# A change to a kernel

A Trainium2 kernel in Tile. Each change is traced through the code before it is run; then its result is given, and at the end why.

## The inputs

From the reference program:

~~~python
kernel_name = 'mk_gnn_preln_d1_gnn_r8_674e66'
~~~

The reference program's inputs, by name, type and shape:

~~~text
x: float32 [6250, 128]
src: int32 [200000]
dst: int32 [200000]
edge_attr_4: float32 [200000, 4]
L0_gnn_t_emb: float32 [512]
L0_gnn_c1_w1: float32 [260, 128]
L0_gnn_c1_b1: float32 [128]
L0_gnn_c1_g: float32 [128]
L0_gnn_c1_bt: float32 [128]
L0_gnn_c1_w2: float32 [128, 128]
L0_gnn_c1_b2: float32 [128]
L0_gnn_c2_w1: float32 [260, 128]
L0_gnn_c2_b1: float32 [128]
L0_gnn_c2_g: float32 [128]
L0_gnn_c2_bt: float32 [128]
L0_gnn_c2_w2: float32 [128, 128]
L0_gnn_c2_b2: float32 [128]
L0_gnn_tm_w: float32 [512, 128]
L0_gnn_tm_b: float32 [128]
L0_gnn_n1_g: float32 [128]
L0_gnn_n1_b: float32 [128]
L0_gnn_n2_g: float32 [128]
L0_gnn_n2_b: float32 [128]
L0_gnn_qw: float32 [128, 128]
L0_gnn_qb: float32 [128]
L0_gnn_kw: float32 [128, 128]
L0_gnn_kb: float32 [128]
L0_gnn_vw: float32 [128, 128]
L0_gnn_vb: float32 [128]
L0_gnn_ew: float32 [4, 8]
L0_gnn_eb: float32 [8]
L0_gnn_ow: float32 [128, 128]
L0_gnn_ob: float32 [128]
L0_gnn_an_g: float32 [128]
L0_gnn_an_b: float32 [128]
~~~

## The kernel

This version passes the check below. Parts that the changes do not touch are left out, as marked.

~~~python
from contextlib import ExitStack
import concourse.bass as bass
import concourse.tile as tile
from concourse import mybir, bass_isa
from concourse.masks import make_identity
from concourse._compat import with_exitstack
FP = mybir.dt.float32
BF = mybir.dt.bfloat16
I32 = mybir.dt.int32
AF = mybir.ActivationFunctionType
ALU = mybir.AluOpType
AX = mybir.AxisListType
DVE = mybir.EngineType.DVE
SP = mybir.EngineType.SP
ORDERED = (DVE, SP, mybir.EngineType.Activation, mybir.EngineType.PE)
STOP = object()
PSUM = bass.MemoryType.PSUM
DRAM = bass.MemoryType.DRAM
P = 128
D = 128
H = 8
HD = 16
NT = 1
CH = NT * P
TPC = 8
EPC = TPC * P
G = 8
GC = 2
BN = 4
LG = 2
WN = 112
SOON = 24
KE = 5
KW = WN + KE
DB = D + H
PITCH = D + 4
VK = H * (HD + 1)
KV = 2 * D
EPS = 1e-5
BIG = 1e30
PAD_DST = 1 << 20
@with_exitstack
def kernel_body(ctx: ExitStack, tc: tile.TileContext, x, src, dst, eat, w, out):
    nc = tc.nc
    N = x.shape[0]
    EI = src.shape[1]
    NCH = -(-EI // TPC)
    EW = NCH * TPC
    NW = -(-N // P)
    FULL = N // P
    TAIL = N - FULL * P
    const = ctx.enter_context(tc.tile_pool(name="const", bufs=1))
    tab = ctx.enter_context(tc.tile_pool(name="tab", bufs=1))
    dram = ctx.enter_context(tc.tile_pool(name="dram", bufs=1, space=DRAM))
    gpc = ctx.enter_context(ExitStack())
    gp_conv = gpc.enter_context(tc.tile_pool(name="gpc", bufs=4))
    hpc = gpc.enter_context(tc.tile_pool(name="hpc", bufs=1))
    h0 = hpc.tile([P, NW, D], FP, name="h0")
    def by_chunk(t):
        return t.rearrange("p (c t) -> p c t", t=TPC)
    ident = const.tile([P, P], FP, name="ident")
    make_identity(nc, ident)
    iota_i = hpc.tile([P, P], I32, name="iota_i")
    nc.gpsimd.iota(iota_i, pattern=[[1, P]], base=0, channel_multiplier=0)
    iota_pi = const.tile([P, 1], I32, name="iota_pi")
    nc.gpsimd.iota(iota_pi, pattern=[[1, 1]], base=0, channel_multiplier=1)
    iota_j = const.tile([P, P], FP, name="iota_j")
    iota_p = const.tile([P, 1], FP, name="iota_p")
    eps_t = const.tile([P, 1], FP, name="eps_t")
# ... lines 70 to 72 left out
    minus_p = const.tile([P, 1], FP, name="minus_p")
    nc.vector.tensor_scalar(minus_p, iota_p, -1.0, None, ALU.mult)
    src_i = const.tile([P, EW], I32, name="src_i")
    wab = {i: hpc.tile([P, 2 * D], FP, name=f"wab_{i}") for i in (1, 2)}
    def load_wab(i):
        for j in range(2):
            nc.sync.dma_start(out=wab[i][:, j * D:(j + 1) * D], in_=w[f"c{i}_w1"][j * D:(j + 1) * D, :])
    def centre(pool, t, n):
        mean = pool.tile([P, 2 * H], FP, name="mean")
        np_ = t.shape[0]
        nc.vector.tensor_reduce(mean[:np_, :n], t.rearrange("p (g c) -> p g c", c=HD), AX.X, ALU.add)
        nc.vector.scalar_tensor_tensor(
            t.rearrange("p (g c) -> p g c", c=HD), mean[:np_, :n, None].to_broadcast([np_, n, HD]),
            -1.0 / HD, t.rearrange("p (g c) -> p g c", c=HD), ALU.mult, ALU.add)
    rows = {}
    def load_row(queue, name):
        v = w[name]
        rows[name] = const.tile([P, D], FP, name=f"r_{name}")
        queue.dma_start(
            out=rows[name], in_=bass.AP(tensor=v.tensor, offset=v.offset, ap=[[0, P], [1, D]]))
    def attribute_rows(pool, i):
        t = pool.tile([5, D], FP, name="wcb")
        nc.sync.dma_start(out=t[0:4, :], in_=w[f"c{i}_w1"][2 * D:2 * D + 4, :])
        nc.sync.dma_start(out=t[4:5, :], in_=w[f"c{i}_b1"][None, :])
        return t
    flat = tab.tile([P, (NW + 1) * VK], FP, name="flat")
    U = flat[:, :(NW + 1) * PITCH].rearrange("p (w c) -> p w c", c=PITCH)
    T = flat.rearrange("p (w h c) -> p w h c", h=H, c=HD + 1)
    cnt = tab.tile([P, 2, NW], FP, name="cnt")
    M = tab.tile([P, NW + 1, H], FP, name="M")
    kf = tab.tile([P, 1], FP, name="kf")
    h2_d = dram.tile([NW * P, D], FP, name="h2_d")
    a_d = {i: dram.tile([(NW + 1) * P, D], FP, name=f"a_d{i}") for i in (1, 2, 3)}
    b_d = {i: dram.tile([NW * P, D], FP, name=f"b_d{i}") for i in (1, 2)}
    kv_d = dram.tile([NW * P, KV], FP, name="kv_d")
    wc_d = {i: dram.tile([KE, D], FP, name=f"wc_d{i}") for i in (1, 2)}
    web_d = dram.tile([KE, DB], FP, name="web_d")
    dwl_d = dram.tile([P, EW], FP, name="dwl_d")
    dmod_d = dram.tile([P, EW], FP, name="dmod_d")
    rel_d = dram.tile([EW, P], FP, name="rel_d")
    nbs_d = dram.tile([EW, P], BF, name="nbs_d")
    nbe_d = dram.tile([EW, P], BF, name="nbe_d")
    dm0 = const.tile([P, EW], BF, name="dm0")
    ef = const.tile([P, EW], BF, name="ef")
    mask = const.tile([P, 2, NCH], FP, name="mask")
    nm2 = const.tile([P, 2, NCH], FP, name="nm2")
    lo_i = const.tile([P, NCH], I32, name="lo_i")
    w0_i = const.tile([P, NCH], I32, name="w0_i")
    w0_f = const.tile([P, NCH], FP, name="w0_f")
    trips_i = const.tile([1, NCH], I32, name="trips_i")
    nout_i = const.tile([1, 1], I32, name="nout_i")
    NWD = max(0, (NW - 8) // BN * BN)
    fix_i = {i: const.tile([1, 2], I32, name=f"fix_i{i}") for i in (1, 3)}
    def by_node(table_d, wi, m):
        return table_d[wi * P:(wi + m) * P, :].rearrange("(w p) c -> p w c", p=P)
    def to_rows(t, d_, scale, ps, sb, k, queue):
        m = min(4 * P, EW - k)
        full = m // P
# ... lines 131 to 145 left out
    with tc.tile_pool(name="node0", bufs=1) as np_, tc.tile_pool(name="prep", bufs=1) as pp, \
            tc.tile_pool(name="rot", bufs=3) as rt, tc.tile_pool(name="rows", bufs=2) as rp, \
            tc.tile_pool(name="ps_t", bufs=3, space=PSUM) as pst, \
            tc.tile_pool(name="ps_o", bufs=4, space=PSUM) as pso:
        A = h0
        if TAIL:
            nc.vector.memset(A[:, FULL, :], 0.0)
        d_i = pp.tile([P, EW], I32, name="d_i")
        prev_i = pp.tile([P, EW], I32, name="prev_i")
        step = 8
        def load_x(a, eng):
            b = min(a + step, FULL)
            if b > a:
                eng.dma_start(out=A[:, a:b, :], in_=x[a * P:b * P, :].rearrange("(w p) c -> p w c", p=P))
# ... lines 160 to 183 left out
        zeros = np_.tile([P, D], FP, name="zeros")
# ... lines 185 to 187 left out
        st0 = np_.tile([P, 3, NW], FP, name="st0")
        keep = {}
        for a in range(0, NW, 4):
# ... lines 191 to 196 left out
            sq = rt.tile([P, 4, D], FP, name="sq0")
# ... lines 198 to 203 left out
            tp = pst.tile([P, 4, P], FP, name="tp")
            for i in range(m):
                nc.tensor.transpose(tp[:, i, :], A[:, a + i, :], ident)
            tT = np_.tile([P, 4, P], FP, name=f"tT{a}")
            nc.scalar.copy(tT[:, :m, :], tp[:, :m, :])
            o = pso.tile([P, 4, P], FP, name="o")
            for i in range(m):
                nc.tensor.matmul(o[:, i, :], lhsT=tT[:, i, :], rhs=wab[1][:, D:], start=True, stop=True)
            b = rt.tile([P, 4, D], FP, name="b0")
# ... lines 213 to 215 left out
        d_f = pp.tile([P, EW], FP, name="d_f")
        nc.vector.tensor_copy(d_f, d_i)
        red = pp.tile([P, 2, NCH], FP, name="red")
        redm = pp.tile([P, 2, NCH], FP, name="redm")
        tmp = pp.tile([P, EW], FP, name="tmp")
        not_first = pp.tile([P, 1], FP, name="not_first")
# ... lines 222 to 229 left out
        for a, (m, tT) in keep.items():
            o = pso.tile([P, 4, P], FP, name="o")
            for i in range(m):
                nc.tensor.matmul(o[:, i, :], lhsT=tT[:, i, :], rhs=wab[1][:, :D], start=True, stop=True)
            b = rt.tile([P, 4, D], FP, name="a0")
            nc.scalar.copy(b[:, :m, :], o[:, :m, :])
            last = nc.sync.dma_start(out=by_node(a_d[1], a, m), in_=b[:, :m, :])
        low = pp.tile([P, NCH], FP, name="low")
        nc.vector.tensor_scalar(low, redm[:, 0, :], -1.0, None, ALU.mult)
        good = pp.tile([P, NCH], FP, name="good")
        nc.vector.tensor_scalar(good, redm[:, 1, :], 0.5, None, ALU.is_lt)
        rel = pp.tile([P, EW], FP, name="rel")
        nc.vector.tensor_tensor(
            by_chunk(rel), by_chunk(d_f), low[:, :, None].to_broadcast([P, NCH, TPC]), ALU.subtract)
        main = pp.tile([P, EW], FP, name="main")
# ... lines 245 to 249 left out
        for k in range(0, EW, 4 * P):
            for _ in to_rows(rel, rel_d, 1.0, pst.tile([P, 4, P], FP, name="tp"),
                             rp.tile([P, 4, P], FP, name="sb"), k, nc.scalar):
# ... lines 253 to 256 left out
        lm_i = pp.tile([P, NCH], I32, name="lm_i")
        nc.vector.tensor_scalar(lm_i, lo_i, P - 1, None, ALU.bitwise_and)
        lm = pp.tile([P, NCH], FP, name="lm")
# ... lines 260 to 262 left out
        dm_i = pp.tile([P, EW], I32, name="dm_i")
# ... lines 264 to 267 left out
    NPK = 3
    pk = [const.tile([P, DB], FP, name=f"pk{j}") for j in range(NPK)]
    for t in pk:
        nc.vector.memset(t, 0.0)
    temb = hpc.tile([P, D], FP, name="temb")
    squares = {n: const.tile([P, D], FP, name=f"w_{n}") for n in ("c1_w2", "c2_w2", "ow")}
    qkv_t = const.tile([P, 3, D], FP, name="qkv_t")
    def spread(i):
        sizes, n = ([1, 1, 4, 6], G) if i == 3 else ([GC] + [1] * 4, GC)
        rest, out = NCH, []
        while rest:
            out.insert(0, min(rest, sizes.pop(0) if sizes else n))
            rest -= out[0]
        return out
    def steps_of(i):
        ends, due, n = {}, {}, 0
        for m in spread(i):
            ends[n + m] = list(range(n, n + m))
            due.setdefault(n + m + (i == 3 or n < NCH - SOON), []).extend(ends[n + m])
            n += m
        waiting, todo, left = [], [], NCH
        while left:
            n = len(todo)
            waiting += due.get(n, ())
            steps = min([m for m in due if m > n], default=n + 1) - n
            k = -(-len(waiting) // steps)
            todo.append(waiting[:k])
            waiting = waiting[k:]
            left -= k
        return ends, todo
    def plan_batches(i):
        ends, todo = steps_of(i)
        out, done = [], 0
        for n, now in enumerate(todo):
            done += len(now)
            if n % 8 == (4 if i == 3 else 1) and n > (40 if i == 3 else 80) and n + 6 < NCH \
                    and (i == 3 or n + 5 in ends):
                out.append((n, max(done - 3, 0)))
        return out if NWD else []
    plans = {1: plan_batches(1), 3: plan_batches(3)}
    plans[2] = plans[1]
    at_i = {i: const.tile([1, max(len(plans[i]), 1)], I32, name=f"at_i{i}") for i in (1, 3)}
    for i in (1, 3):
        plans[i] = plan_batches(i)
    def deferred(dp, ps):
        def tiles(*names):
            return [dp.tile([P, EW], t, name=n) for n, t in names]
        i1, i2, f1, f2 = tiles(("i1", I32), ("i2", I32), ("f1", FP), ("f2", BF))
        def batches():
            later = dp.tile([1, NCH + 1], FP, name="later")
            zero = dp.tile([1, NCH], FP, name="zero")
# ... lines 319 to 324 left out
            for i in (1, 3):
# ... lines 326 to 329 left out
                row = dp.tile([1, NCH], FP, name="brow")
# ... lines 331 to 334 left out
                row2 = dp.tile([1, NCH], FP, name="brow2")
# ... lines 336 to 340 left out
        def to_mend():
            for i in (1, 3):
                t = dp.tile([1, 2], FP, name="mend")
                q = dp.tile([1, 1], I32, name="mend_i")
# ... lines 345 to 353 left out
        last = {i: dp.tile([1, 1], FP, name=f"last{i}") for i in (1, 3)}
        most = dp.tile([1, 1], FP, name="most")
        red = dp.tile([P, NCH], FP, name="redd")
        is_end = dp.tile([P, 2], FP, name="is_end")
        row = dp.tile([1, 4, NCH], FP, name="row")
        hi_i = dp.tile([1, NCH], I32, name="hi_i")
        def bank():
            return ps.tile([P, 4, P], FP, name="nd", tag="nd")
        def as_row(t, to):
            for k in range(0, NCH, P):
# ... lines 364 to 367 left out
                col = dp.tile([P, 1], FP, name="col")
# ... lines 369 to 375 left out
        def in_rows(t, d_):
            for k in range(0, EW, 4 * P):
                yield from to_rows(t, d_, -BIG, bank(), dp.tile([P, 4, P], BF, name="sbd"), k, nc.sync)
        def weights():
# ... lines 380 to 389 left out
            web = dp.tile([5, DB], FP, name="web")
# ... lines 391 to 407 left out
        def time():
            TD = w["t_emb"].shape[0]
            KT = TD // P
            te = dp.tile([P, KT], FP, name="te")
            nc.sync.dma_start(out=te, in_=w["t_emb"].rearrange("(k p) -> p k", p=P))
            tmw = dp.tile([P, KT, D], FP, name="tmw")
# ... lines 414 to 417 left out
            teb = dp.tile([P, KT, P], FP, name="teb")
# ... lines 419 to 498 left out
    WHY = "a window of the table, by the prep above"
    def value(t, c, engine, top):
        return nc.values_load(t[0:1, c:c + 1] if isinstance(c, int) else t[0:1, bass.ds(c, 1)],
                              engines=[engine], min_val=0, max_val=top,
                              skip_runtime_bounds_check_because=WHY)
    class Chunk:
        oh = None
    def load_group(c, pools):
        n = min(LG, NCH - c)
        m = min(n * TPC, EI - c * TPC)
        t = pools["ohT"].tile([P, LG, EPC], FP, name="ohT")
        f = t.rearrange("p c e -> p (c e)")
        nc.sync.dma_start(
            out=f[:WN, :m * P],
            in_=rel_d[c * TPC:c * TPC + m, :].rearrange("t p -> (t p)")[None, :].to_broadcast([WN, m * P]))
        nc.sync.dma_start(out=f[WN:KW, :m * P], in_=eat[:, c * EPC:c * EPC + m * P])
        pools[c // LG] = t
# ... lines 516 to 518 left out
        k.nt = min(TPC, EI - c * TPC)
        at = slice(c * TPC, c * TPC + k.nt)
        k.src, k.dm = src_i[:, at], dm0[:, at]
# ... lines 522 to 524 left out
        first = value(lo_i, c, SP, N - 1)
# ... lines 526 to 531 left out
    def compared(k):
        nc.scalar.activation(k.ohT[:WN, :], k.ohT[:WN, :], AF.Square, bias=minus_p[:WN])
        nc.scalar.activation(k.ohT[:WN, :], k.ohT[:WN, :], AF.Relu, bias=1.0, scale=-4.0)
    def gather(k, g, table_d):
        for t in range(k.nt):
            nc.gpsimd.indirect_dma_start(
                out=g[:, t, :table_d.shape[1]], out_offset=None, in_=table_d,
                in_offset=bass.IndirectOffsetOnAxis(ap=k.src[:, t:t + 1], axis=0))
    def onehot(k, pools, iota):
        k.oh = pools["oh"].tile([P, TPC, P], FP, name="oh")
        return nc.vector.tensor_tensor(
            k.oh[:, :k.nt, :], iota[:, None, :].to_broadcast([P, k.nt, P]),
            k.dm[:, :, None].to_broadcast([P, k.nt, P]), ALU.is_equal)
    def mend(i, body, pools, batch):
        why = "a count of loops, by the prep above"
        some = nc.values_load(fix_i[i][0:1, 0:1], min_val=0, max_val=1, skip_runtime_bounds_check_because=why)
        with tc.For_i(0, some, 1):
            leftovers(body, pools)
            if NWD:
                n = nc.values_load(fix_i[i][0:1, 1:2], min_val=0, max_val=NWD // BN,
                                   skip_runtime_bounds_check_because=why)
                with tc.For_i(0, n, 1) as r:
                    batch(nc.s_assert_within(NWD - BN - r * BN, 0, NWD - BN, skip_runtime_bounds_check_because=WHY))
    def leftovers(body, pools):
# ... lines 556 to 559 left out
        def at(c, m):
            return slice(c * m, (c + 1) * m) if isinstance(c, int) else bass.ds(c * m, m)
        def one(c):
# ... lines 563 to 565 left out
            with tc.For_i(0, n, 1) as r:
                k = Chunk()
                k.nt = TPC
                k.ea = lp.tile([KE, EPC], FP, name="l_ea")
# ... lines 570 to 573 left out
                else:
                    k.src = lp.tile([P, TPC], I32, name="l_src")
                    nc.sync.dma_start(out=k.src, in_=src[:, at(c, TPC)])
                    nc.sync.dma_start(out=k.ea, in_=eat[:, at(c, EPC)])
                dw = lp.tile([P, TPC], FP, name="l_dw")
                nc.sync.dma_start(out=dw, in_=dwl_d[:, at(c, TPC)])
                k.dm = lp.tile([P, TPC], FP, name="l_dm")
# ... lines 581 to 593 left out
    def left_rows(k, pools, rows_d, bank):
        lp = pools["left"]
        k.rows = lp.tile([P, DB], FP, name="l_rows")
# ... lines 597 to 599 left out
        k.ohf = lp.tile([P, TPC, P], FP, name="l_ohf")
# ... lines 601 to 606 left out
    def in_order(start):
        last = {}
        for i in nc.cur_bb.bb.instructions[start:]:
            if i.engine in last:
                tc.add_manual_dep(
                    i, last[i.engine].name,
                    mybir.DependencyInfo(mybir.DependencyClass.NoSync, mybir.DependencyReason.DATA),
                    reason="in_order")
            if i.engine in ORDERED:
                last[i.engine] = i
    def pipeline(i, stage, aside=iter(())):
        start = len(nc.cur_bb.bb.instructions)
        ends, todo = steps_of(i)
        starts = {n: j for j, (n, _) in enumerate(plans[i])}
        ahead = stage.ahead
        ks, under_way = {}, []
        for c in range(ahead):
            ks[c] = stage.fetch(c)
            compared(ks[c])
        stage.products(ks[0])
        for n, seconds in enumerate(todo):
            if n + ahead < NCH:
                ks[n + ahead] = stage.fetch(n + ahead)
            if n + 1 < NCH and stage.soon:
                stage.products(ks[n + 1])
            run = [ks[c] for c in ends.get(n, ())]
            stage.root(run)
            if n + ahead < NCH and stage.soon:
                compared(ks[n + ahead])
            stage.second(run, [ks.pop(c) for c in seconds])
            if n < NCH:
                stage.first(ks[n])
            stage.finish()
            if n + ahead < NCH and not stage.soon:
                compared(ks[n + ahead])
            if n + 1 < NCH and not stage.soon:
                stage.products(ks[n + 1])
            if n < NCH:
                stage.early(ks, n)
            if n in starts:
                for _ in aside:
                    pass
                under_way.append(stage.batch(starts[n]))
            for g in list(under_way):
                if next(g, STOP) is STOP:
                    under_way.remove(g)
            if n > 4:
                next(aside, None)
            if n < NCH:
                stage.reduce(ks[n])
        stage.flush()
        for g in (*under_way, aside):
            for _ in g:
                pass
        in_order(start)
    class Nodes:
        def __init__(self, pool, bank):
            self.pool, self.bank = pool, bank
        def tile(self, m, tag, **kw):
            return self.pool.tile([P, BN, D], FP, name=f"n_{tag}", tag=tag, **kw)[:, :m, :]
        def turned(self, t, m, tag="x"):
            tp = self.bank()
            for j in range(m):
                nc.tensor.transpose(tp[:, j, :], t[:, j, :], ident)
            out = self.tile(m, tag)
            nc.scalar.copy(out, tp[:, :m, :])
            return out
        def times(self, tT, m, rhs):
            o = self.bank()
            for j in range(m):
                nc.tensor.matmul(o[:, j, :], lhsT=tT[:, j, :], rhs=rhs, start=True, stop=True)
            return o[:, :m, :]
        def squares_of(self, A, m):
            sq = self.tile(m, "x")
            nc.scalar.activation(sq, A, AF.Square)
            return sq.rearrange("p w (g c) -> p (w g) c", c=HD)
        def scaled(self, A, m, g, b):
            n = m * H
            v = A.rearrange("p w (g c) -> p (w g) c", c=HD)
            nc.vector.tensor_tensor(v, v, self.rs[:, :n, None].to_broadcast([P, n, HD]), ALU.mult)
            for r, op in ((g, ALU.mult), (b, ALU.add)):
                nc.vector.tensor_tensor(A, A, rows[r][:, None, :].to_broadcast([P, m, D]), op)
    def rows_of(table_d, w, m):
        at = bass.ds(w * P, m * P) if not isinstance(w, int) else slice(w * P, (w + m) * P)
        return table_d[at, :].rearrange("(w p) c -> p w c", p=P)
    def span(w, m):
        return bass.ds(w, m) if not isinstance(w, int) else slice(w, w + m)
    def conv_nodes(b, i, w, m, idle=0):
        at = span(w, m)
        c = b.pool.tile([P, 2, BN], FP, name="n_c")
# ... lines 697 to 703 left out
        st = b.tile(m, "x")
# ... lines 705 to 710 left out
        A = b.tile(m, "A")
# ... lines 712 to 727 left out
        for _ in range(idle):
# ... lines 729 to 739 left out
        for rhs, bias, d_ in ends:
# ... lines 741 to 745 left out
            t = b.tile(m, "o")
# ... lines 747 to 755 left out
    def attention_nodes(b, w, m):
        at = span(w, m)
        rec = b.pool.tile([P, BN, H], FP, name="n_rec")[:, :m, :]
        nc.vector.tensor_scalar(rec, T[:, at, :, HD], 1e-6, None, ALU.max)
        nc.vector.reciprocal(rec, rec)
        st = b.tile(m, "x")
# ... lines 762 to 764 left out
        hx = [b.pool.tile([P, BN, D], FP, name=f"n_{n}") for n in ("h2", "xr")]
        nc.sync.dma_start(out=hx[0][:, :m, :], in_=rows_of(h2_d, w, m))
        whole = m if not isinstance(w, int) else min(m, FULL - w)
        if whole > 0:
            nc.sync.dma_start(out=hx[1][:, :whole, :], in_=rows_of(x, w, whole))
# ... lines 770 to 773 left out
        yield
        o = b.times(tT, m, squares["ow"])
        yield
        A = b.tile(m, "A")
        nc.vector.tensor_tensor(A, o, rows["ob"][:, None, :].to_broadcast([P, m, D]), ALU.add)
        sq = b.squares_of(A, m)
        yield
# ... lines 781 to 794 left out
    def nodes_of(b, i, w, m):
        return attention_nodes(b, w, m) if i == 3 else conv_nodes(b, i, w, m)
    def own_root(b, var, n):
        sd = b.pool.tile([P, BN * H], FP, name="n_sd")
        nc.scalar.activation(sd[:, :n], var[:, :n], AF.Sqrt, bias=eps_t, scale=1.0 / HD)
        yield
        b.rs = b.pool.tile([P, BN * H], FP, name="n_rs")
        nc.vector.reciprocal(b.rs[:, :n], sd[:, :n])
    def with_root(b, batch):
        var = b.pool.tile([P, BN * H], FP, name="n_var")
        b.var = lambda: var
        for r in batch:
            yield
            if r == "root":
                yield from own_root(b, var, BN * H)
    def batch_at_once(b, i, w):
        for _ in with_root(b, nodes_of(b, i, w, BN)):
            pass
    def last_nodes(i):
        with tc.tile_pool(name="lastn", bufs=1) as lp, tc.tile_pool(name="lastp", bufs=6, space=PSUM) as ps:
            n = NW - NWD
            var, sd, rs = (lp.tile([P, n * H], FP, name=f"ln_{t}") for t in ("var", "sd", "rs"))
            going = []
            for a in range(0, n, 3):
                m = min(3, n - a)
                b = Nodes(lp_of(lp, a), lambda: ps.tile([P, BN, D], FP, name="ln_ps"))
# ... lines 821 to 829 left out
    class lp_of:
        def __init__(self, pool, a):
            self.pool, self.a = pool, a
        def tile(self, shape, dtype, name, tag=None):
            rot = {} if tag not in ("x", "o") else {"bufs": 2}
            return self.pool.tile(shape, dtype, name=f"{name}_{self.a}", tag=f"{tag or name}_{self.a}", **rot)
    def conv(i):
# ... lines 837 to 840 left out
        with ExitStack() as es:
            pool = lambda n, b, **kw: es.enter_context(tc.tile_pool(name=f"{n}{i}", bufs=b, **kw))
# ... lines 843 to 846 left out
            hs = [hp.tile([P, TPC, PITCH], FP, name=f"h{j}") for j in range(GC + 2)]
# ... lines 848 to 850 left out
            cps = ps_.tile([P, 4 * D], FP, name="cps")
# ... lines 852 to 856 left out
            nodes = Nodes(np_of(np_, "A", "o"), lambda: nd.tile([P, BN, D], FP, name="nd", tag="nd"))
            side = es.enter_context(ExitStack())
            aside = iter(())
            if i == 1:
                aside = deferred(side.enter_context(tc.tile_pool(name="dp", bufs=1)), nd)
            def over_edges(r, n):
                return r[:, None, :].to_broadcast([P, n, D])
            def hidden(k, terms):
                k.m = ps_.tile([P, TPC, D], FP, name="m", tag="m", bufs=2)
                for t in range(k.nt):
                    for j, (lhs, rhs) in enumerate(terms):
                        nc.tensor.matmul(k.m[:, t, :], lhsT=lhs[:, t * P:(t + 1) * P], rhs=rhs,
                                         start=(j == 0), stop=(j == len(terms) - 1))
            def first(k, var, j):
                n = k.nt
                k.mt = k.h[:, :n, :D]
                nc.vector.tensor_tensor(k.mt, k.m[:, :n], k.g[:, :n], ALU.add)
                sq = wk.tile([P, TPC, D], FP, name="sq")
                nc.scalar.activation(sq[:, :n], k.mt, AF.Square)
                at = j * TPC * H
                return lambda: nc.vector.tensor_reduce(
                    var[:, at:at + n * H], sq[:, :n].rearrange("p t (g c) -> p (t g) c", c=HD), AX.X, ALU.add)
            NV = GC * TPC * H
            def deviations(n, var, also=0):
                sd = vp.tile([P, NV + BN * H], FP, name="sd")
                nc.scalar.activation(sd[:, :n + also], var[:, :n + also], AF.Sqrt, bias=eps_t, scale=1.0 / HD)
                return sd
            def normed(k):
                nc.vector.tensor_tensor(
                    k.mt.rearrange("p t (g c) -> p t g c", c=HD), k.mt.rearrange("p t (g c) -> p t g c", c=HD),
                    k.rs.rearrange("p (t g) -> p t g", g=H)[:, :, :, None].to_broadcast([P, k.nt, H, HD]), ALU.mult)
                nc.vector.tensor_tensor(k.mt, k.mt, over_edges(gam, k.nt), ALU.mult)
                nc.vector.tensor_tensor(k.mt, k.mt, over_edges(bet, k.nt), ALU.add)
                nc.scalar.activation(k.mt, k.mt, AF.Silu)
            def summed(k):
                k.u = ps_.tile([P, 3, PITCH], FP, name="u", tag="u", bufs=2)
                for t in range(k.nt):
                    nc.tensor.matmul(k.u[:, 0, :wide], lhsT=k.oh[:, t, :], rhs=k.h[:, t, :wide],
                                     start=(t == 0), stop=(t == k.nt - 1))
            def by_window(k):
                for q in range(2):
                    nc.scalar.activation(k.u[:, 1 + q, :wide], k.u[:, 0, :wide], AF.Copy,
                                         scale=mask[:, q, k.c:k.c + 1])
            def add_late(k):
                s = U[:, bass.ds(value(w0_i, k.c, DVE, NW - 1), 2), :wide]
                nc.vector.tensor_tensor(s, s, k.u[:, 1:, :wide], ALU.add)
            class Stage:
# ... lines 904 to 906 left out
                def fetch(self, c):
                    k = loads(c, pools, a_d[i], self.ahead)
                    k.g = gp.tile([P, TPC, D], FP, name="g")
                    gather(k, k.g, b_d[i])
                    k.h = hs[c % len(hs)]
                    return k
                def finish(self):
                    pass
                def products(self, k):
                    hidden(k, [(k.ohT[:KW], k.pk[:KW, :D])])
                def first(self, k):
                    if self.j == 0:
                        self.var = vp.tile([P, NV + BN * H], FP, name="var")
                    k.reduce = first(k, self.var, self.j)
                    self.j += 1
                def reduce(self, k):
                    k.reduce()
                def early(self, ks, n):
                    for k in [ks[c] for c in sorted(ks) if c <= n and ks[c].oh is None][:1]:
                        if n == NCH - 1 or k.c <= self.next:
                            onehot(k, pools, iota)
                def root(self, run):
                    if run:
                        n = sum(k.nt for k in run) * H
                        self.sd = deviations(n, self.var, NV + BN * H - n if self.roots else 0)
                        self.j = 0
                def second(self, run, ks):
                    if run and ks and run[0].c <= ks[-1].c:
                        self.inverse(run)
                        run = []
                    for k in ks:
                        self.next = k.c + 1
                        if k.oh is None:
                            onehot(k, pools, iota)
                        if self.late:
                            add_late(self.late.pop(0))
                        normed(k)
                        summed(k)
                        if self.sums:
                            by_window(self.sums[0])
                            self.late.append(self.sums.pop())
                        self.sums.append(k)
                    self.inverse(run)
                def inverse(self, run):
                    if run:
                        n = sum(k.nt for k in run) * H
                        nc.vector.reciprocal(rs_ps[:, :n], self.sd[:, :n])
                        for j, k in enumerate(run):
                            k.rs = rs_ps[:, j * TPC * H:(j * TPC + k.nt) * H]
                        if self.roots:
                            nodes.rs = np_.tile([P, BN * H], FP, name="n_rs")
                            nc.vector.reciprocal(nodes.rs, self.sd[:, NV:])
                        self.roots = False
                def batch(self, j):
                    w = nc.values_load(at_i[1][0:1, j:j + 1], engines=[DVE, SP], min_val=0,
                                       max_val=max(NWD - BN, 0), skip_runtime_bounds_check_because=WHY)
                    for r in conv_nodes(nodes, i, w, BN, idle=4 if j + 1 < len(plans[i]) else 0):
                        self.roots |= r == "root"
                        yield
                def flush(self):
                    for k in self.late:
                        add_late(k)
                    by_window(self.sums[0])
                    add_late(self.sums[0])
# ... lines 971 to 975 left out
            wcl = pools["left"].tile([KE, D], FP, name="wcl")
            nc.sync.dma_start(out=wcl, in_=wc_d[i])
            def left(k):
                left_rows(k, pools, a_d[i], nodes.bank)
                k.g = gp.tile([P, TPC, D], FP, name="g")
# ... lines 981 to 983 left out
                var = vp.tile([P, NV + BN * H], FP, name="var")
# ... lines 985 to 993 left out
    class np_of:
        def __init__(self, pool, *two):
            self.pool, self.two = pool, two
        def tile(self, shape, dtype, name, tag=None):
            rot = {} if tag not in self.two else {"bufs": 2}
            return self.pool.tile(shape, dtype, name=name, tag=tag or name, **rot)
# ... lines 1000 to 1006 left out
    with ExitStack() as es:
        pool = lambda n, b, **kw: es.enter_context(tc.tile_pool(name=f"{n}a", bufs=b, **kw))
        pools = {"oh": pool("oh", 2), "ps": pool("ps", 1, space=PSUM)}
        gp, wk, vp = pool("gp", G + 3), pool("wk", 2), pool("vp", 1)
        ps_ = pools["ps"]
        us = [ps_.tile([P, 512], FP, name=f"us{j}") for j in range(2)]
        AL, UP, IO = VK + H + 1, VK + 3 * H + 1, 3 * VK + 3 * H + 1
        iota_b = wk.tile([P, D], BF, name="iota_b")
        nc.vector.tensor_copy(iota_b, iota_j)
        for u in us:
            nc.vector.tensor_copy(u[:, IO:IO + D // 2], iota_b.bitcast(FP))
        def iota_of(k):
            return us[k.c % 2][:, IO:IO + D // 2].bitcast(BF)
        def banks():
            return ps_.tile([P, 2, 512], FP, name="blk", tag="blk")
        def bank():
            return banks()[:, 0, :].rearrange("p (t e) -> p t e", e=P)
        nodes = Nodes(np_of(pool("np", 1)), bank)
        TB = 3
        WHOLE = TPC // TB
        def products(k, terms):
            k.qe = ps_.tile([P, WHOLE + 1, 512], FP, name="qe", tag="qe")
            for t in range(k.nt):
                at = t % TB * DB
                for j, (lhs, rhs) in enumerate(terms):
                    nc.tensor.matmul(k.qe[:, t // TB, at:at + DB], lhsT=lhs[:, t * P:(t + 1) * P], rhs=rhs,
                                     start=(j == 0), stop=(j == len(terms) - 1))
        def banks_of(nt):
            full, rest = divmod(nt, TB)
            return [(slice(0, full), TB)] * (full > 0) + [(slice(full, full + 1), rest)] * (rest > 0)
        def logits(k, lg):
            ebs = wk.tile([P, TPC, H], FP, name="ebs")
            parts = []
            for b, n in banks_of(k.nt):
                qe = k.qe[:, b, :n * DB].rearrange("p b (t c) -> p b t c", c=DB)
                t = slice(b.start * TB, b.start * TB + n * (b.stop - b.start))
                parts.append((qe, t, n))
                kk = k.g[:, t, :D].rearrange("p (b t) c -> p b t c", t=n)
                nc.vector.tensor_tensor(kk, qe[:, :, :, :D], kk, ALU.mult)
            for qe, t, n in parts:
                nc.scalar.copy(ebs[:, t, :].rearrange("p (b t) c -> p b t c", t=n), qe[:, :, :, D:])
            l3 = wk.tile([P, TPC, H], FP, name="l3")
            nc.vector.tensor_reduce(
                l3[:, :k.nt], k.g[:, :k.nt, :D].rearrange("p t (h c) -> p t h c", c=HD), AX.X, ALU.add)
            nc.vector.tensor_tensor(lg[:, :k.nt], l3[:, :k.nt], ebs[:, :k.nt], ALU.add)
        def load_runs(run, bp):
            nb = {}
            for name, d_ in (("nbs", nbs_d), ("nbe", nbe_d)):
                nb[name] = bp.tile([G * H, EPC], BF, name=name)
                for j, c in enumerate(run):
                    n = min(TPC, EI - c * TPC)
                    nc.sync.dma_start(
                        out=nb[name][j * H:(j + 1) * H, :n * P],
                        in_=d_[c * TPC:c * TPC + n, :].rearrange("t p -> (t p)")[None, :].to_broadcast([H, n * P]))
            return nb
        def maxima(run, lg, nb, bp):
            n, c0 = len(run), run[0].c
            nt = max(k.nt for k in run)
            q, m = n * H, nt * P
            fw = bp.tile([G * H, EPC], FP, name="fw")
            lt = banks().rearrange("p a c -> p (a c)")[:q, :m]
            for a in range(2):
                for t in range(4 * a, min(4 * a + 4, nt)):
                    nc.tensor.transpose(
                        lt[:, t * P:(t + 1) * P], lg[:, t, :n, :].rearrange("p c h -> p (c h)"), ident)
                yield
            nc.vector.tensor_tensor_scan(lt, nb["nbs"][:q, :m], lt, -BIG, ALU.add, ALU.max)
            nc.vector.tensor_tensor_scan(
                fw[:q, m - 1::-1], nb["nbe"][:q, m - 1::-1], lt[:, ::-1], -BIG, ALU.add, ALU.max)
            rm = banks()[:, 0, :].rearrange("p (t g h) -> p t g h", t=TPC, g=G)
            for t in range(nt):
                nc.tensor.transpose(rm[:, t, :n, :].rearrange("p c h -> p (c h)"), fw[:q, t * P:(t + 1) * P], ident[:q, :q])
            yield
            wl = vp.tile([P, TPC, G, H], FP, name="wl")
            e3 = ef[:, c0 * TPC:(c0 + n) * TPC].rearrange("p (c t) -> p t c", t=TPC)
            nc.vector.tensor_tensor(lg[:, :nt, :n, :], lg[:, :nt, :n, :], rm[:, :nt, :n, :], ALU.subtract)
            pe = ps_.tile([P, TPC, G, H], FP, name="pe", tag="pe")
            nc.scalar.activation(pe[:, :nt, :n, :], lg[:, :nt, :n, :], AF.Exp)
            for t in range(nt):
                nc.vector.tensor_tensor(
                    wl[:, t, :n, :], rm[:, t, :n, :], e3[:, t, :, None].to_broadcast([P, n, H]), ALU.mult)
            for j, k in enumerate(run):
                k.pe, k.wl = pe[:, :k.nt, j, :], wl[:, :k.nt, j, :]
        def weighted(k):
            k.v = vp.tile([P, TPC, VK + H + 1], FP, name="v", bufs=2)
            v4 = k.v[:, :, :VK].rearrange("p t (h c) -> p t h c", c=HD + 1)
            nc.scalar.copy(v4[:, :k.nt, :, HD], k.pe)
            nc.vector.tensor_tensor(
                v4[:, :k.nt, :, :HD], k.g[:, :k.nt, D:].rearrange("p t (h c) -> p t h c", c=HD),
                k.pe[:, :, :, None].to_broadcast([P, k.nt, H, HD]), ALU.mult)
        def sums(k, wide):
            k.u = us[k.c % 2]
            for t in range(k.nt):
                nc.tensor.matmul(k.u[:, :wide], lhsT=k.oh[:, t, :], rhs=k.v[:, t, :wide],
                                 start=(t == 0), stop=(t == k.nt - 1))
        def merge(k, m, tt, cm, n):
            mn = wk.tile([P, n, H], FP, name="mn")
            nc.vector.tensor_tensor(mn, cm, m, ALU.max)
            d = wk.tile([P, 2, n, H], FP, name="d")
            nc.vector.tensor_tensor(d[:, 0], m, mn, ALU.subtract)
            nc.vector.tensor_tensor(d[:, 1], cm, mn, ALU.subtract)
            nc.vector.tensor_copy(m, mn)
            k.al = k.u[:, AL:AL + n * H].rearrange("p (q h) -> p q h", h=H)
            nc.scalar.activation(k.al, d[:, 0], AF.Exp)
            k.be = wk.tile([P, n, H], FP, name="be")
            nc.scalar.activation(k.be, d[:, 1], AF.Exp)
        def add(k, tt, n):
            tt = tt.rearrange("p q (h c) -> p q h c", c=HD + 1)
            nc.vector.tensor_tensor(tt, tt, k.al[:, :, :, None].to_broadcast([P, n, H, HD + 1]), ALU.mult)
            up = k.u[:, UP:UP + n * VK].rearrange("p (q h c) -> p q h c", h=H, c=HD + 1)
            u = k.u[:, :VK].rearrange("p (h c) -> p h c", c=HD + 1)
            for q in range(n):
                nc.vector.tensor_tensor(
                    up[:, q], u, k.be[:, q, :, None].to_broadcast([P, H, HD + 1]), ALU.mult)
            nc.vector.tensor_tensor(tt, tt, up, ALU.add)
        t3 = flat.rearrange("p (w c) -> p w c", c=VK)
        def merge_late(k):
            pres = k.u[:, VK + H:VK + H + 1]
            nm = wk.tile([P, 2], FP, name="nm")
            nc.vector.scalar_tensor_tensor(
                nm, pres.to_broadcast([P, 2]), BIG, nm2[:, :, k.c], ALU.mult, ALU.add)
            cm = wk.tile([P, 2, H], FP, name="cm")
            nc.vector.tensor_tensor(
                cm, k.u[:, None, VK:VK + H].to_broadcast([P, 2, H]), nm[:, :, None].to_broadcast([P, 2, H]), ALU.add)
            merge(k, M[:, bass.ds(k.win, 2), :], None, cm, 2)
        def add_late(k):
            add(k, t3[:, bass.ds(k.win, 2), :], 2)
        class Stage:
            ahead, soon = 2, False
            sums, late, nb = [], [], None
            lg, j = None, 0
            def __init__(self, bp):
                self.bp = bp
                self.runs = list(steps_of(3)[0].values())
                self.nb = load_runs(self.runs.pop(0), bp)
            def fetch(self, c):
                k = loads(c, pools, a_d[3], self.ahead)
                k.g = gp.tile([P, TPC, KV], FP, name="g")
                gather(k, k.g, kv_d)
                return k
            def products(self, k):
                products(k, [(k.ohT[:KW], k.pk[:KW])])
            def first(self, k):
                if self.j == 0:
                    self.lg = wk.tile([P, TPC, G, H], FP, name="lg")
                logits(k, self.lg[:, :, self.j, :])
                self.j += 1
            def reduce(self, k):
                pass
            def early(self, ks, n):
                pass
            def root(self, run):
                if self.nb is None and self.runs:
                    self.nb = load_runs(self.runs.pop(0), self.bp)
            def second(self, run, ks):
                pieces = iter(())
                if run:
                    pieces = maxima(run, self.lg, self.nb, self.bp)
                    self.nb, self.j = None, 0
                for n, k in enumerate(ks):
                    mine = pieces if n == len(ks) - 1 else iter(())
                    next(mine, None)
                    onehot(k, pools, iota_of(k))
                    if self.sums:
                        self.sums[0].win = value(w0_i, self.sums[0].c, DVE, NW - 1)
                    next(mine, None)
                    if self.late:
                        add_late(self.late.pop(0))
                    next(mine, None)
                    weighted(k)
                    nc.scalar.copy(k.v[:, :k.nt, VK:VK + H], k.wl)
                    nc.scalar.copy(k.v[:, :k.nt, VK + H], ef[:, k.c * TPC:k.c * TPC + k.nt])
                    sums(k, VK + H + 1)
                    if self.sums:
                        merge_late(self.sums[0])
                        self.late.append(self.sums.pop())
                    self.sums.append(k)
                self.pieces = pieces
            def finish(self):
                for _ in self.pieces:
                    pass
            def batch(self, j):
                w = nc.values_load(at_i[3][0:1, j:j + 1], engines=[DVE, SP], min_val=0,
                                   max_val=max(NWD - BN, 0), skip_runtime_bounds_check_because=WHY)
                return with_root(nodes, attention_nodes(nodes, w, BN))
            def flush(self):
                self.sums[0].win = value(w0_i, self.sums[0].c, DVE, NW - 1)
                for k in self.late:
                    add_late(k)
                merge_late(self.sums[0])
                add_late(self.sums[0])
        with tc.tile_pool(name="bpa", bufs=1) as bp, tc.tile_pool(name="ohTa", bufs=2) as pools["ohT"]:
            pipeline(3, Stage(bp))
        pools["left"] = pool("left", 1)
        webl = pools["left"].tile([KE, DB], FP, name="webl")
        nc.sync.dma_start(out=webl, in_=web_d)
        def left(k):
# ... lines 1204 to 1206 left out
            k.g = gp.tile([P, TPC, KV], FP, name="g")
            gather(k, k.g, kv_d)
            products(k, [(k.ohf.rearrange("p t e -> p (t e)"), k.rows), (k.ea, webl)])
            lg = lp.tile([P, TPC, H], FP, name="l_lg")
            logits(k, lg)
            neg = lp.tile([P, 4, P], FP, name="l_neg")
            part = lp.tile([P, H, 2], FP, name="l_part")
            junk = lp.tile([P, 4, P], FP, name="l_junk")
# ... lines 1215 to 1222 left out
            cm = lp.tile([P, H], FP, name="l_cm")
            nc.vector.tensor_reduce(cm, part, AX.X, ALU.max)
            me = ps_.tile([P, TPC, H], FP, name="l_me", tag="pe")
# ... lines 1226 to 1229 left out
            k.pe = lp.tile([P, TPC, H], FP, name="l_pe")
# ... lines 1231 to 1238 left out
_WEIGHTS = ['t_emb', 'c1_w1', 'c1_b1', 'c1_g', 'c1_bt', 'c1_w2', 'c1_b2', 'c2_w1', 'c2_b1', 'c2_g',
            'c2_bt', 'c2_w2', 'c2_b2', 'tm_w', 'tm_b', 'n1_g', 'n1_b', 'n2_g', 'n2_b', 'qw', 'qb',
            'kw', 'kb', 'vw', 'vb', 'ew', 'eb', 'ow', 'ob', 'an_g', 'an_b']
def kernel(**inputs):
# ... lines 1243 to 1248 left out
    def columns(a, fill):
        flat = np.full((chunks * CH,), fill, a.dtype)
        flat[:n_edges] = a
        return np.ascontiguousarray(flat.reshape(chunks, NT, P).transpose(2, 0, 1).reshape(P, chunks * NT))
# ... lines 1253 to 1257 left out
    def given(name, a):
        arrays[f"in_{name}_dram"] = a
        return nc.dram_tensor(f"in_{name}_dram", a.shape, mybir.dt.from_np(a.dtype), kind="ExternalInput").ap()
    args = [given("x", x), given("src", columns(src, 0)), given("dst", columns(dst, PAD_DST)), given("eat", eat)]
    w = {n: given(n, np.ascontiguousarray(inputs[f"L0_gnn_{n}"])) for n in _WEIGHTS}
    out = nc.dram_tensor("out_0_dram", x.shape, FP, kind="ExternalOutput").ap()
# ... lines 1264 to 1268 left out
~~~

## The check

Each version is built for the chip and then run in the instruction-level simulator with its race detector on. The run must end, and the outputs must be finite and agree with the reference within bounds. A version can fail by a data race, a semaphore race, a deadlock, NaN or inf, wrong values, a read of memory that it has not written, or a refusal by the build. The simulator fills memory that was never written with NaN and refuses most reads of bytes that still belong to an earlier tile. Tile gives a tile its slot at its first write; tiles of one tag take their slots in the order in which the code first writes them, while other ready work may be reordered; a deadlock over slots is found when the kernel is built.

## Change 1, to the kernel above

~~~diff
--- before.py
+++ after.py
@@ -30,6 +30,8 @@
 LG = 2
 WN = 112
 SOON = 24
+TAILS = [7, 7, 6, 5, 4, 3, 4]
+BY_ACT = 60
 KE = 5
 KW = WN + KE
 DB = D + H
@@ -273,7 +275,7 @@
     squares = {n: const.tile([P, D], FP, name=f"w_{n}") for n in ("c1_w2", "c2_w2", "ow")}
     qkv_t = const.tile([P, 3, D], FP, name="qkv_t")
     def spread(i):
-        sizes, n = ([1, 1, 4, 6], G) if i == 3 else ([GC] + [1] * 4, GC)
+        sizes, n = (TAILS[::-1], G) if i == 3 else ([GC] + [1] * 4, GC)
         rest, out = NCH, []
         while rest:
             out.insert(0, min(rest, sizes.pop(0) if sizes else n))
@@ -283,7 +285,7 @@
         ends, due, n = {}, {}, 0
         for m in spread(i):
             ends[n + m] = list(range(n, n + m))
-            due.setdefault(n + m + (i == 3 or n < NCH - SOON), []).extend(ends[n + m])
+            due.setdefault(n + m + (n < NCH - (sum(TAILS) if i == 3 else SOON)), []).extend(ends[n + m])
             n += m
         waiting, todo, left = [], [], NCH
         while left:
@@ -619,7 +621,7 @@
         ends, todo = steps_of(i)
         starts = {n: j for j, (n, _) in enumerate(plans[i])}
         ahead = stage.ahead
-        ks, under_way = {}, []
+        ks, under_way, said = {}, [], {}
         for c in range(ahead):
             ks[c] = stage.fetch(c)
             compared(ks[c])
@@ -633,22 +635,25 @@
             stage.root(run)
             if n + ahead < NCH and stage.soon:
                 compared(ks[n + ahead])
-            stage.second(run, [ks.pop(c) for c in seconds])
-            if n < NCH:
-                stage.first(ks[n])
+            first = (lambda k: lambda: stage.first(k))(ks[n]) if n < NCH else None
+            if stage.second(run, [ks.pop(c) for c in seconds], first) and first:
+                first()
             stage.finish()
             if n + ahead < NCH and not stage.soon:
                 compared(ks[n + ahead])
             if n + 1 < NCH and not stage.soon:
                 stage.products(ks[n + 1])
             if n < NCH:
-                stage.early(ks, n)
+                stage.early(ks, n, todo[n + 1])
             if n in starts:
                 for _ in aside:
                     pass
                 under_way.append(stage.batch(starts[n]))
             for g in list(under_way):
-                if next(g, STOP) is STOP:
+                if said.get(g) == "held" and n + 1 in ends:
+                    continue
+                said[g] = next(g, STOP)
+                if said[g] is STOP:
                     under_way.remove(g)
             if n > 4:
                 next(aside, None)
@@ -771,7 +776,7 @@
             nc.sync.dma_start(out=hx[1][:TAIL, whole, :], in_=x[FULL * P:N, :])
         yield
         tT = b.turned(st, m)
-        yield
+        yield "held"
         o = b.times(tT, m, squares["ow"])
         yield
         A = b.tile(m, "A")
@@ -804,7 +809,7 @@
         var = b.pool.tile([P, BN * H], FP, name="n_var")
         b.var = lambda: var
         for r in batch:
-            yield
+            yield r
             if r == "root":
                 yield from own_root(b, var, BN * H)
     def batch_at_once(b, i, w):
@@ -921,7 +926,7 @@
                     self.j += 1
                 def reduce(self, k):
                     k.reduce()
-                def early(self, ks, n):
+                def early(self, ks, n, then):
                     for k in [ks[c] for c in sorted(ks) if c <= n and ks[c].oh is None][:1]:
                         if n == NCH - 1 or k.c <= self.next:
                             onehot(k, pools, iota)
@@ -930,7 +935,7 @@
                         n = sum(k.nt for k in run) * H
                         self.sd = deviations(n, self.var, NV + BN * H - n if self.roots else 0)
                         self.j = 0
-                def second(self, run, ks):
+                def second(self, run, ks, first):
                     if run and ks and run[0].c <= ks[-1].c:
                         self.inverse(run)
                         run = []
@@ -947,6 +952,7 @@
                             self.late.append(self.sums.pop())
                         self.sums.append(k)
                     self.inverse(run)
+                    return True
                 def inverse(self, run):
                     if run:
                         n = sum(k.nt for k in run) * H
@@ -1131,6 +1137,11 @@
             merge(k, M[:, bass.ds(k.win, 2), :], None, cm, 2)
         def add_late(k):
             add(k, t3[:, bass.ds(k.win, 2), :], 2)
+        def onehot_by_act(k):
+            k.oh = pools["oh"].tile([P, TPC, P], FP, name="oh")
+            for t in range(k.nt):
+                nc.scalar.activation(k.oh[:, t, :], iota_j, AF.Square, bias=k.dm[:, t:t + 1], scale=-1.0)
+            nc.scalar.activation(k.oh[:, :k.nt, :], k.oh[:, :k.nt, :], AF.Relu, bias=1.0, scale=-1.0)
         class Stage:
             ahead, soon = 2, False
             sums, late, nb = [], [], None
@@ -1153,20 +1164,35 @@
                 self.j += 1
             def reduce(self, k):
                 pass
-            def early(self, ks, n):
-                pass
+            def early(self, ks, n, then):
+                if then and then[0] >= NCH - BY_ACT:
+                    onehot_by_act(ks[then[0]])
             def root(self, run):
                 if self.nb is None and self.runs:
                     self.nb = load_runs(self.runs.pop(0), self.bp)
-            def second(self, run, ks):
+            def second(self, run, ks, first):
                 pieces = iter(())
                 if run:
                     pieces = maxima(run, self.lg, self.nb, self.bp)
                     self.nb, self.j = None, 0
+                own = bool(run and ks and ks[0] is run[0])
+                if own:
+                    next(pieces, None)
+                    for k in ks[1:2]:
+                        onehot_by_act(k)
+                    if first:
+                        first()
+                    if self.sums:
+                        self.sums[0].win = value(w0_i, self.sums[0].c, DVE, NW - 1)
+                    if self.late:
+                        add_late(self.late.pop(0))
+                    for _ in pieces:
+                        pass
                 for n, k in enumerate(ks):
                     mine = pieces if n == len(ks) - 1 else iter(())
                     next(mine, None)
-                    onehot(k, pools, iota_of(k))
+                    if k.oh is None:
+                        onehot(k, pools, iota_of(k))
                     if self.sums:
                         self.sums[0].win = value(w0_i, self.sums[0].c, DVE, NW - 1)
                     next(mine, None)
@@ -1182,6 +1208,7 @@
                         self.late.append(self.sums.pop())
                     self.sums.append(k)
                 self.pieces = pieces
+                return not own
             def finish(self):
                 for _ in self.pieces:
                     pass
~~~

### Trace

1. Hunks in order.
- `TAILS`, `BY_ACT`: constants; `sum(TAILS)` = 36.
- `spread`: attention runs now end 8, …, 8, 7, 7, 6, 5, 4, 3, 4.
- `steps_of`: a run with start n ≥ NCH−36 is due at step n+m, one step sooner. This also moves `plans[3]` and `at_i[3]`.
- `pipeline`: `first` is passed into `second`; `early` gets `todo[n+1]`; a generator that said "held" skips a step before a run end.
- `attention_nodes` yields "held"; `with_root` passes `r` on.
- Conv stage: signatures, `return True`.
- `onehot_by_act`: ScalarE writes an "oh" tile (bufs 2) from `iota_j` and `k.dm`.
- Attention `early` and `second`: tags "oh", "lg" (bufs 2), "blk" (1 slot, 2 banks), "pe", "wl" (1 slot), `us`, and "g" (11 slots).

2. Conv path. `second` returns True, so `first()` follows it as before, and the due rule for i ≠ 3 is unchanged. `todo[n+1]` for n = NCH−1 exists, since the last run is due at step NCH or later.

3. Schedule, with E = NCH. Run starts are S0 = E−36, then E−29, E−22, E−16, E−11, E−7, E−4. The 8-run before S0 covers E−44..E−37 and is due at E−35.
- Step E−36: `waiting` holds E−45, the last chunk of the earlier run; k = 1.
- Step E−35: 8 waiting, next due E−29, steps 6: k = 2, 2, 1, 1, 1, 1.
- Step E−29: 7 over 7 steps, 1 each.
- Step E−22: 7 over 6: 2, 1, 1, 1, 1, 1.
- Step E−16: 6 over 5. Step E−11: 5 over 4. Step E−7: 4 over 3. Each starts with 2.
- Step E−4: 3 over 4: 1, 1, 1, 0.
- Step E: 4 at once.

`waiting` is empty at each due step, so `ks[0] is run[0]` holds at E−29 and every later run end, and not at E−36.

4. Slots of "g": are 11 enough? At step n the fetch of n+2 precedes the seconds. Step E−36 holds E−45..E−34, which is 12 tiles. The passing code has that count in steady state, so it needs resolving. The gather of n+2 waits for the tile 11 back, n−9, whose last reader is `weighted` in the same step's `second`. GpSimd is not in `ORDERED`, and that `weighted` does not need the gather, so no cycle forms. Other steps:
- E−35 waits on E−44, seconded in that step.
- E−29 fetches E−27 and waits on E−38, already done.
- The tail has fewer tiles live.

5. `early`: is `ks[then[0]]` present, with `dm` set? `then[0]` belongs to a run ended by step n+1, so the chunk is ≤ n, fetched and not yet popped. `if then` covers the empty step E−1. At step E, `ks[0]` has `oh` None and takes `onehot` on VectorE.

6. Values of `onehot_by_act`. The first activation gives (dm − j)², the second relu(1 − that). For integer dm this is 1 at j = dm and ≤ 0 elsewhere, provided Square of ±1 is not below 1. The Trainium skill, "ScalarE: Activation LUTs", budgets square at 1 ULP, so any leak is near 1e-7. Large pad values stay finite after squaring. `iota_j` is in `const`, and the printed `iota_b` copy already reads it; its write is in lines left out.

7. Operand legality. `bias=k.dm[:, t:t+1]` is a [128,1] bf16 SBUF pointer at a 2-byte offset, which is element-aligned. The skill allows a per-partition SBUF pointer bias with bf16 or fp32 operands. It does not say that a bf16 bias beside an fp32 input is refused. This stays open as a small build risk, with no printed line deciding it.

8. Slots of "oh" (2). In a steady tail step, `early` writes oh(c+1) after `sums(c)` was issued, and needs the release of oh(c−1), long done.
- Own step E−22: oh(ks0) comes from `early`. oh(ks1) is written by ScalarE after the first four transposes and needs the tile two back, released by `sums` of the previous step, earlier on TensorE. `early` then writes a third tile after `sums(ks0)`, and `sums(ks0)` depends on nothing later on ScalarE.
- Step E: c0's `oh` is None, so c1's tile is written first, then c0's on VectorE. Those two fill both slots. c2 waits for `sums(c1)` and c3 for `sums(c0)`, both issued earlier.

9. "lg" in an own step. `maxima` binds `self.lg` as an argument before `self.j` becomes 0. `first()` then allocates the second "lg" slot, and its previous owner was last read by the `Exp` of the run before. Old and new lg are separate tiles. At step E `first` is None.

10. "pe" and "wl" have one slot each: can the new `Exp` write precede readers of the old run? In an own step, all chunks of the old run went through `weighted` and the `k.wl` copy in earlier steps (step 3). The pieces are drained before the loop, so `k.pe` is set before `weighted(ks0)`. At E−36, chunk E−45 is weighted first and `finish` drains afterwards, as before.

11. `us` parity. Entering an own step, `late` = [c−2] and `sums` = [c−1]. The prologue runs `add_late(c−2)`. In the loop `late` is empty, `sums(c)` overwrites `us[c%2]` after that add has read it, and `merge_late(c−1)` follows. For ks1, `add_late(c−1)` precedes `sums(c+1)`. The add of c−2 still precedes the merge of c−1, and the second load of `win` has the same value. TensorE, ScalarE and VectorE accesses to one bank lie within one tile, where Tile serialises them.

12. "blk", one slot, shared with node batches. `lt` is live from the first transpose to the second scan, and `first()` uses only "qe" and SBUF. All pieces end within `second` or `finish`, before generators advance.
- `turned` copies its bank out at once.
- `times` leaves `o` live over one `yield`, and VectorE reads it in the next step after `second`. If that step ran `maxima`, its VectorE scan would precede the reader of `o` while its transposes waited for the slot, a cycle under `in_order`.
- The hold closes it: after "held", `times` is skipped when `n + 1 in ends`. Runs near the batches are at least 3 long, so the following step has no run end.
- `with_root` forwards "held". The final drain ignores holds and has no `maxima` between its steps.

13. Batch planning. `done` in `plan_batches` comes from the same `todo`. After step n, adds lag the seconds by two chunks, and `done − 3` covers this. The code that builds `at_i` is partly left out. A batch needs 9 steps, plus one if held, with starts 8 apart. A held batch stays one phase or more ahead of the next, and its remaining phases lie in lines left out.

14. Weighing. No fault follows from the printed lines. The riskiest access is the "blk" slot held by `o` across a run end, closed by `if said.get(g) == "held" and n + 1 in ends`. The remaining risks are the bf16 bias at build and a delayed batch overlapping the next on one-slot node tags. The forecast is that the version passes.

Verdict before the run: it passes the check (chance of passing: 77 in 100).

### Result

The version read memory that it had not written, or went out of bounds.

~~~text
RuntimeError: Attempt to read data for sbuf tensor nbs_49559 (id: 4676) accessed memory that's potentially conflicting with
  - nbs_48754 (line 1061, id: 4577)
~~~

## Trying a fix

The message refuses a read of nbs_49559 (id 4676), because bytes it covers still belong to nbs_48754 (id 4577, line 1061), an earlier tile in the one nbs slot. load_runs fills row block j only to `n * P`, with n capped by `EI - c * TPC`. maxima reads `nb["nbs"][:q, :m]`, where m comes from the largest nt of the run. Only chunk NCH-1 can be short. The old spread put it in a run of one, so both lengths agreed. TAILS now ends in 4, so three full chunks set m and the short chunk's last columns were never loaded. The lg transposes have the same gap. A repair must make every run uniform in nt. Ending TAILS in 3, 1 mends nbs, nbe and lg together; loading more columns would leave lg stale.

~~~diff
--- before.py
+++ after.py
@@ -31,5 +31,5 @@
 WN = 112
 SOON = 24
-TAILS = [7, 7, 6, 5, 4, 3, 4]
+TAILS = [7, 7, 6, 5, 4, 3, 3, 1]
 BY_ACT = 60
 KE = 5
~~~

The short chunk again sets its own m, so every column read was loaded. The sum stays 36 and steps before NCH-4 keep their schedule. Step NCH-1 now seconds three chunks and step NCH one; each third oh waits only for earlier sums. Two adjacent run ends keep a held generator waiting through both, so blk forms no cycle. The remaining risk is a fault elsewhere in the new attention order that this read hid. Chance of passing: 82 in 100.

The patched version passed the check.

The pass bears out the short chunk as the cause, and the patch cures it for `nbs`, `nbe` and `lg`; it was not run on a chip. "A repair must make every run uniform in nt" is false: filling the gaps in all three would do too. The patch gives up the closing run of 4. Run ends now fall at NCH−1 and NCH, so `root` loads the last `nbs` and `nbe` in the step that scans them.

## Why change 1 failed

The rule is the check's: most reads of bytes still belonging to an earlier tile are refused. Before the change `[1, 1, 4, 6]` left the last chunk alone in its run, so the width `load_runs` wrote and the width `maxima` read came from the same `nt`.

On a chip (not run), stale `nbs` columns come after the valid ones in the forward scan. The reversed scan meets stale columns first; harm depends on `nbe_d` values set in lines left out.

The trace in hindsight. No step compared what `load_runs` writes with what `maxima` reads. Step 3 found "Step E: 4 at once" and step 9 said "Old and new lg are separate tiles"; both are true, but neither step asked about a chunk with `nt` below 8. The printed `min(TPC, EI - c * TPC)` beside `max(k.nt for k in run)` showed the gap for any `EI` not divisible by 8. The lines that fix `EI` are left out; that it is not divisible by 8 here is inferred from the refusal and from the pass of the patch. So step 14 is false on "No fault follows from the printed lines".

Steps 5 and 8 are false on "`ks[0]` has `oh` None": the empty list is `todo[E−1]`, seen by `early` at step E−2. At step E−1 `then` is `todo[E]`, so chunk E−4 gets `onehot_by_act`. Its tile is therefore written before c1's, and step 8's waits at step E are swapped: c2 waits for `sums(c0)` and c3 for `sums(c1)`, both issued earlier.

The counts of step 3 recount correctly for the failing version. The trace's two remaining risks, the bf16 bias and the held batch, did not fail the patched version.

To carry over. When a change regroups chunks into runs, follow the short last chunk: for every tile filled per chunk up to that chunk's own length and read per run up to the longest length, compare the two extents.
